# A change to a kernel

A Trainium2 kernel in raw Bass for eight cores. Each change is traced through the code before it is run; then its result is given, and at the end why.

## The inputs

From the reference program:

~~~python
kernel_name = 'mk_vit_tower_cls_d1_tok_img768_r4_4e0fca'
~~~

The reference program's inputs, by name, type and shape, before any split over the cores:

~~~text
x: float32 [64, 224, 224, 3]
cls_tok: float32 [1, 1, 192]
L0_tok_W: float32 [192, 768]
L0_tok_b: float32 [192]
L0_tok_cls_token: float32 [1, 1, 192]
L0_tok_pos_embed: float32 [1, 197, 192]
L0_attn_W_attn: float32 [192, 576]
L0_attn_b_attn: float32 [576]
L0_attn_W_proj: float32 [192, 192]
L0_attn_b_proj: float32 [192]
L0_ffn_phi: float32 [64, 16, 192]
L0_ffn_ln_g: float32 [64, 192]
L0_ffn_ln_b: float32 [64, 192]
L0_ffn_w1: float32 [64, 192, 384]
L0_ffn_b1: float32 [64, 384]
L0_ffn_w2: float32 [64, 384, 192]
L0_ffn_b2: float32 [64, 192]
~~~

## The kernel

This version passes the check below. Parts that the changes do not touch are left out, as marked.

~~~python
from contextlib import ExitStack
import concourse.bass as bass
from concourse import mybir
F32 = mybir.dt.float32
F32R = mybir.dt.float32r
ALU = mybir.AluOpType
ACT = mybir.ActivationFunctionType
AX = mybir.AxisListType
def vit_tower(
    nc: bass.Bass,
    xT_in: bass.AP,
    WT_in: bass.AP,
# ... lines 13 to 25 left out
):
    B, _, KC, TOK = xT_in.shape
    EMB = WT_in.shape[2]
    TT = TOK // 2
# ... lines 30 to 36 left out
    SJ = phiT_in.shape[2]
    SLOTS = 128 * SJ
# ... lines 39 to 47 left out
    PAIRS = NX // 2
    NW = 6
    OWN = 4
    QUARTERS = 4
    REST = EMB - 128
    YW = EMB + 1
    GE = NX // SJ
    GX = 2 * GE
    WIDE = 3 * HID
    DEN_BLOCKS = (-(-2 * TOK // 32), -(-TOK // 32))
    assert TOK == 2 * TT and REST == 64 and GE % 2 == 0 and EMB == 2 * FC
    assert GE * NPX == 128 and B * NPX == 128 and B == 8
    ctx = ExitStack()
    with ctx:
        def sb(name, shape, dtype=F32):
            return ctx.enter_context(nc.sbuf_tensor(name, shape, dtype))
        def sbp(phase, name, shape, dtype=F32):
            return phase.enter_context(nc.sbuf_tensor(name, shape, dtype))
        def sem(name):
            return ctx.enter_context(nc.semaphore(name))
        def wait_past(eng, signal, value):
            if value > 0:
                eng.wait_ge(signal, value)
        ctx.enter_context(nc.allow_non_contiguous_dma(reason="rows of a token's features or of a patch"))
        ct_d = nc.dram_tensor("combine_scratch", (B, 128, SJ * TOK), F32, kind="Internal").ap()
        ps = ctx.enter_context(nc.psum_tensor("ps", [128, 8, 512], F32))
        ident = sb("ident", [128, 128])
        minus_half = sb("minus_half", [128, 32])
        eps_ln = sb("eps_ln", [128, 8])
        spare = sb("spare", [128, 1])
        gT = sb("gT", [128, 3, PAIRS])
        bT = sb("bT", [128, 3, PAIRS])
        b1T = sb("b1T", [128, HC, NX])
        wbuf = [sb("wbuf0", [128, 2 * WIDE]), sb("wbuf1", [128, max(2 * KC * TOK, 2 * WIDE)])]
        wbuf += [sb(f"wbuf{u}", [128, 2 * WIDE]) for u in range(2, OWN)]
        h2_all = sb("h2_all", [TT, B, 2, EMB])
        ein = [sb(f"ein{g}", [128, GX * YW]) for g in range(QUARTERS)]
        ones = sb("ones", [TT, 128])
        xs = sb("xs", [128, SJ, EMB])
        LT_all = [sb(f"LT{u}", [128, SJ, TOK]) for u in range(2)]
        Td_all = [sb(f"Td{u}", [128, SJ, TOK]) for u in range(2)]
        tok_part = sb("tok_part", [128, TOK])
        tok_max = sb("tok_max", [TT, 2])
        tok_bc = sb("tok_bc", [128, TOK])
        tok_diag = sb("tok_diag", [TT, 2, TT])
        phase_a = ExitStack()
        ctx.enter_context(phase_a)
        wqk = sbp(phase_a, "wqk", [LOADED, 2, GROUPS, 128])
        wv = sbp(phase_a, "wv", [LOADED, 2, EMB])
        posb = sbp(phase_a, "posb", [LOADED, 2, EMB])
        h = sbp(phase_a, "h", [TT, 2, EMB])
        xn1 = sbp(phase_a, "xn1", [LOADED, 2, EMB])
        qk_twice = sbp(phase_a, "qk_twice", [128, 2, GROUPS, TOK])
        q_high = sbp(phase_a, "q_high", [128, GROUPS, TOK], F32R)
        xn1T = sbp(phase_a, "xn1T", [FC + 1, 2, TOK])
        bproj = sbp(phase_a, "bproj", [LOADED, EMB])
        mask = sbp(phase_a, "mask", [TT, CAUS])
        WT = wbuf[0][:, WIDE:WIDE + KC * EMB].rearrange("p (k e) -> p k e", k=KC)
        wproj = sbp(phase_a, "wproj", [128, GROUPS, EMB])
        phiT = sbp(phase_a, "phiT", [FC, 2, SJ, 128])
        rest_sign = sbp(phase_a, "rest_sign", [128, 1])
        phisum = sbp(phase_a, "phisum", [FC, 2, NPX])
        phirs = sbp(phase_a, "phirs", [FC, 2, NPX])
        parity = sbp(phase_a, "parity", [128, 1])
        xT = [wbuf[1][:, u * KC * TOK:(u + 1) * KC * TOK].rearrange("p (k t) -> p k t", k=KC) for u in range(2)]
        hb = sbp(phase_a, "hb", [TT, 2, EMB])
        st1 = sbp(phase_a, "st1", [TT, 2, 6])
        mv1 = sbp(phase_a, "mv1", [TT, 2, 2])
        ve1 = sbp(phase_a, "ve1", [TT, 2])
        rs1 = sbp(phase_a, "rs1", [TT, 2])
        qT = sbp(phase_a, "qT", [128, GROUPS, TOK], F32R)
        k_high = sbp(phase_a, "k_high", [128, GROUPS, TOK], F32R)
        k_rest = sbp(phase_a, "k_rest", [128, GROUPS, TOK], F32R)
        vaug = sbp(phase_a, "vaug", [TT, 2, HEADS, 2 * HS])
# ... lines 122 to 129 stand in the diff
        mv2 = sbp(phase_a, "mv2", [TT, 2, 2])
        ve2 = sbp(phase_a, "ve2", [TT, 2])
        rs2 = sbp(phase_a, "rs2", [TT, 2])
        xn2_all = sbp(phase_a, "xn2", [TT, 4, EMB + 1])
        def LT(i):
            return LT_all[i % 2]
        def Td(i):
            return Td_all[i % 2]
        def xn2(i):
            return xn2_all[:, 2 * (i % 2):2 * (i % 2) + 2, :]
        xn2T = sbp(phase_a, "xn2T", [FC, 2, TOK])
        slot_max = sbp(phase_a, "slot_max", [128, SJ])
        E = sbp(phase_a, "E", [TT, 2, SLOTS])
        rz = sbp(phase_a, "rz", [128, SJ])
        w_loaded = [sem(f"w_loaded{u}") for u in range(NW)]
        x_loaded = [sem(f"x_loaded{u}") for u in range(2)]
        WT_loaded = sem("WT_loaded")
        pos_loaded = sem("pos_loaded")
        wqk_loaded = sem("wqk_loaded")
        wv_loaded = sem("wv_loaded")
        phi_loaded = sem("phi_loaded")
        wproj_loaded = sem("wproj_loaded")
        cols_loaded = sem("cols_loaded")
        bproj_loaded = sem("bproj_loaded")
        pool_set = sem("pool_set")
        ident_set = sem("ident_set")
        mask_set = sem("mask_set")
        dve_set = sem("dve_set")
        ps_set = sem("ps_set")
        parity_ready = sem("parity_ready")
        rest_sign_ready = sem("rest_sign_ready")
        posb_ready = sem("posb_ready")
        phisq_ready = sem("phisq_ready")
        phisum_ready = sem("phisum_ready")
        phieps_ready = sem("phieps_ready")
        phirs_ready = sem("phirs_ready")
        phin_ready = sem("phin_ready")
        phisq = E[0:FC, :, :].rearrange("p c (j q) -> p c j q", j=SJ)
        posadd = xn1[:, :, :]
        def load_x(eng, i):
            eng.dma_start(xT[i % 2], xT_in[i]).then_inc(x_loaded[i % 2], 16)
        def load_w(eng, p):
            eng.dma_start(wbuf[p % NW][:, 0:2 * WIDE], w12_in[p]).then_inc(w_loaded[p % NW], 16)
        def setup_sp(sp):
            load_x(sp, 0)
            sp.dma_start(posb[:, :, :], pos_in).then_inc(pos_loaded, 16)
            sp.dma_start(wqk[:, :, :, :], Wqk_in).then_inc(wqk_loaded, 16)
            sp.dma_start(phiT[:, :, :, :], phiT_in).then_inc(phi_loaded, 16)
            load_x(sp, 1)
            sp.dma_start(wproj[:, :, :], W_proj).then_inc(wproj_loaded, 16)
        def setup_act(act):
            act.dma_start(WT[:, :, :], WT_in).then_inc(WT_loaded, 16)
            act.dma_start(posadd, tok_in).then_inc(pos_loaded, 16)
            act.dma_start(wv[:, :, :], Wv_in).then_inc(wv_loaded, 16)
            act.dma_start(bproj[:, :], b_proj).then_inc(bproj_loaded, 16)
            for dst, src in ((gT, gT_in), (bT, bT_in), (b1T, b1T_in)):
                act.dma_start(dst[:, :, :], src).then_inc(cols_loaded, 16)
        def setup_pool(pool):
            pool.memset(ident[:, :], 0.0).then_inc(pool_set, 1)
            pool.memset(minus_half[:, :], -0.5).then_inc(pool_set, 1)
            pool.memset(eps_ln[:, :], EPS).then_inc(pool_set, 1)
            pool.memset(mask[:, :], 0.0).then_inc(pool_set, 1)
            pool.memset(ones[:, :], 1.0).then_inc(pool_set, 1)
            pool.wait_ge(pool_set, 5)
            pool.affine_select(out=ident[:, :], in_=ident[:, :], compare_op=ALU.not_equal, fill=1.0,
                               base=0, pattern=[[-1, 128]], channel_multiplier=1).then_inc(ident_set, 1)
            for c in (0, 2):
                m = mask[:, c * TT:(c + 1) * TT]
                pool.affine_select(out=m, in_=m, compare_op=ALU.is_ge, fill=FAR, base=0,
                                   pattern=[[-1, TT]], channel_multiplier=1).then_inc(mask_set, 1)
        def setup_phi_pool(pool):
            pool.wait_ge(phieps_ready, 1)
            pool.tensor_tensor(phirs[:, :, :].rearrange("f c p -> f (c p)"),
                               phisum[:, :, :].rearrange("f c p -> f (c p)"),
                               minus_half[0:FC, :], ALU.pow).then_inc(phirs_ready, 1)
        def setup_dve(dve):
            dve.memset(ps[:, 0:5, 192:512], 1.0).then_inc(ps_set, 1)
            dve.memset(vaug[:, :, :, :], 1.0)
            dve.memset(xn1T[FC:FC + 1, 0, :], 1.0)
            dve.memset(xn2_all[:, :, EMB:], 1.0).then_inc(dve_set, 1)
            dve.wait_ge(ident_set, 1)
            dve.tensor_reduce(parity[:, :], ident[:, :].rearrange("p (s u r) -> p s u r", s=4, u=2)[:, :, 1, :],
                              AX.XY, ALU.add).then_inc(parity_ready, 1)
            dve.wait_ge(parity_ready, 1)
            dve.tensor_scalar(rest_sign[:, :], parity[:, :], -2.0, 1.0, ALU.mult, ALU.add).then_inc(rest_sign_ready, 1)
            dve.wait_ge(pos_loaded, 32)
            dve.tensor_tensor(posb[0:TT, :, :], posb[0:TT, :, :], posadd[0:TT, :, :], ALU.add).then_inc(posb_ready, 1)
        def setup_norms_act(act):
            act.wait_ge(phi_loaded, 16)
            for c in range(2):
                act.activation(phisq[:, c, :, :], phiT[:, c, :, :], ACT.Square).then_inc(phisq_ready, 1)
        def setup_norms_dve(dve):
            dve.wait_ge(phisq_ready, 2)
            for c in range(2):
                dve.tensor_reduce(phisum[:, c, :], phisq[:, c, :, :].rearrange("f j (p n) -> f p j n", p=NPX),
                                  AX.XY, ALU.add).then_inc(phisum_ready, 1)
            dve.wait_ge(phisum_ready, 2)
            dve.tensor_scalar(phisum[:, :, :], phisum[:, :, :], EPS_NORM, None, ALU.add).then_inc(phieps_ready, 1)
        def setup_phi_dve(dve):
            dve.wait_ge(phirs_ready, 1)
            for c in range(2):
                v_ = phiT[:, c, :, :].rearrange("f j (p n) -> f j p n", p=NPX)
                dve.tensor_tensor(v_, v_, phirs[:, c, :].unsqueeze(1).unsqueeze(3).broadcast_to([FC, SJ, NPX, GE]),
                                  ALU.mult).then_inc(phin_ready, 1)
        Z_ready = sem("Z_ready")
        h_ready = sem("h_ready")
        hb_ready = sem("hb_ready")
        st1_ready = sem("st1_ready")
        mv1_ready = sem("mv1_ready")
        ve1_ready = sem("ve1_ready")
        rs1_ready = sem("rs1_ready")
        xn1_ready = sem("xn1_ready")
        xn1T_ready = sem("xn1T_ready")
        xn1T_copied = sem("xn1T_copied")
        qk_ready = sem("qk_ready")
        qk_spread = sem("qk_spread")
        q_high_ready = sem("q_high_ready")
        q_split = sem("q_split")
        k_high_ready = sem("k_high_ready")
        k_split = sem("k_split")
        v_ready = sem("v_ready")
        v_copied = sem("v_copied")
        S_ready = sem("S_ready")
        S_masked = sem("S_masked")
        mn_ready = sem("mn_ready")
        P_ready = sem("P_ready")
        PT_ready = sem("PT_ready")
        PT_copied = sem("PT_copied")
        O_ready = sem("O_ready")
        rden_ready = sem("rden_ready")
        dcol_ready = sem("dcol_ready")
        rcol_ready = sem("rcol_ready")
        den_moved = sem("den_moved")
        onT_ready = sem("onT_ready")
        proj_ready = sem("proj_ready")
        h2_ready = sem("h2_ready")
        st2_ready = sem("st2_ready")
        mv2_ready = sem("mv2_ready")
        ve2_ready = sem("ve2_ready")
        rs2_ready = sem("rs2_ready")
        xn2_ready = sem("xn2_ready")
        xn2T_ready = sem("xn2T_ready")
        xn2T_copied = sem("xn2T_copied")
# ... lines 273 to 278 stand in the diff
        tdiag_ready = sem("tdiag_ready")
        tbc_ready = sem("tbc_ready")
        tbc_copied = sem("tbc_copied")
        U_ready = sem("U_ready")
        CT_ready = sem("CT_ready")
        Td_first_ready = sem("Td_first_ready")
        Td_ready = sem("Td_ready")
        TdT_ready = sem("TdT_ready")
        E_ready = sem("E_ready")
        CT_stored = [sem(f"CT_stored{u}") for u in range(2)]
        Xs_ready = sem("Xs_ready")
        rz_ready = sem("rz_ready")
        xs_ready = sem("xs_ready")
        ein_loaded = [sem(f"ein_loaded{g}") for g in range(QUARTERS)]
        smax_last_ready = sem("smax_last_ready")
        Td_last_ready = sem("Td_last_ready")
        TdT_last_ready = sem("TdT_last_ready")
        E_last_ready = sem("E_last_ready")
        LAST = B - 1
        LAST_TURN_BANK = (5, 0, 1, 2)
        def seg(bank, width=TOK):
            return ps[:, bank, 0:2 * width].rearrange("p (c t) -> p c t", c=2)
        def embed_bank(i):
            return 6 if i == 1 else 4
        def weigh_bank(i, j):
            return 3 if j < 2 else 0 if i == LAST else 4
        def keep_busy(pe, bank, times):
            for _ in range(times):
                pe.matmul(ps[:, bank, 0:128], ident[:, :], ident[:, :], start=True, stop=True)
        class pe_att:
            @staticmethod
            def embed(pe, i, t):
                if t == 0:
                    if i == 0:
                        pe.wait_ge(ps_set, 1)
                        pe.wait_ge(WT_loaded, 16)
                    pe.wait_ge(x_loaded[i % 2], (i // 2 + 1) * 16)
                    if i >= 2:
                        pe.wait_ge(v_copied, i)
                for k in range(KC):
                    mm = pe.matmul(ps[0:TT, embed_bank(i), t * EMB:(t + 1) * EMB], xT[i % 2][:, k, t * TT:(t + 1) * TT],
                                   WT[:, k, :], start=(k == 0), stop=(k == KC - 1))
                if t == 1:
                    mm.then_inc(Z_ready, 1)
            @staticmethod
            def turn(pe, i, src, bank, ready, done):
                if i == 0:
                    pe.wait_ge(ident_set, 1)
                pe.wait_ge(ready, i + 1)
                for t in range(2):
                    for c in range(2):
                        mm = pe.transpose(ps[0:FC, bank, c * TOK + t * TT:c * TOK + (t + 1) * TT],
                                          src[0:TT, t, c * FC:(c + 1) * FC], ident[0:TT, 0:TT])
                mm.then_inc(done, 1)
            @staticmethod
            def qk(pe, i, j):
                if j == 0:
                    if i == 0:
                        pe.wait_ge(wqk_loaded, 16)
                    pe.wait_ge(xn1T_copied, i + 1)
                    wait_past(pe, v_copied, i)
                o = ps[:, 4 + j // 2, (j % 2) * TOK:(j % 2 + 1) * TOK]
                for c in range(2):
                    n = FC + 1 - c
                    mm = pe.matmul(o, wqk[0:n, c, j, :], xn1T[0:n, c, :], start=(c == 0), stop=(c == 1))
                mm.then_inc(qk_ready, 1)
            @staticmethod
            def v(pe, i):
                if i == 0:
                    pe.wait_ge(wv_loaded, 16)
                for t in range(2):
                    for c in range(2):
                        n = FC + 1 - c
                        mm = pe.matmul(ps[0:TT, 4, t * EMB:(t + 1) * EMB], xn1T[0:n, c, t * TT:(t + 1) * TT],
                                       wv[0:n, c, :], start=(c == 0), stop=(c == 1))
                mm.then_inc(v_ready, 1)
            @staticmethod
            def scores(pe, i, j):
# ... lines 357 to 363 left out
                for lo, n, qs in ((0, TE, slice(0, TT)), (TE, TOK, slice(TT, TOK))):
                    for k, keys in enumerate((k_high, k_rest)):
# ... lines 366 to 383 left out
            def weigh(pe, i, part, embedded):
                pe.wait_ge(PT_copied, i * GROUPS + 2 + part)
                pe.wait_ge(v_copied, i + 1)
                if part == 0:
                    wait_past(pe, LT_copied, 4 * i)
                elif i < LAST:
                    pe.wait_ge(qk_spread, embedded)
                    wait_past(pe, E_ready, 2 * i - 1)
                for j in ((0, 1), (2,))[part]:
                    o = ps[:, weigh_bank(i, j), (j % 2) * TOK:(j % 2 + 1) * TOK].rearrange("p (c t) -> p c t", c=2)
# ... lines 394 to 401 left out
            def proj(pe, i):
                if i == 0:
                    pe.wait_ge(wproj_loaded, 16)
                pe.wait_ge(onT_ready, 2 * (i + 1))
# ... lines 406 to 410 left out
        class act_att:
            @staticmethod
            def turn(act, i, dst, bank, ready, done):
                act.wait_ge(ready, i + 1)
                act.activation(dst[0:FC, :, :], ps[0:FC, bank, 0:2 * TOK].rearrange("p (c t) -> p c t", c=2),
# ... lines 416 to 448 left out
                               ps[0:TT, 0:3, 0:HG * TT],
                               ACT.Copy).then_inc(PT_copied, 1)
        def layernorm_stats(dve, i, src, st, mv, src_ready, st_ready, mv_ready):
            dve.wait_ge(src_ready, i + 1)
            for t in range(2):
                s_ = dve.bn_stats(st[:, t, :], src[:, t, :])
            s_.then_inc(st_ready, 1)
            dve.wait_ge(st_ready, i + 1)
            dve.memset(spare[:, :], 0.0)
            for t in range(2):
                s_ = dve.bn_aggr(mv[:, t, :], st[:, t, :])
            s_.then_inc(mv_ready, 1)
        class dve_att:
            @staticmethod
            def embed(dve, i):
                dve.wait_ge(Z_ready, i + 1)
                wait_past(dve, hb_ready, i)
                if i == 0:
                    dve.wait_ge(posb_ready, 1)
                dve.tensor_tensor(h[:, :, :], ps[0:TT, embed_bank(i), 0:2 * EMB].rearrange("p (t e) -> p t e", t=2),
                                  posb[0:TT, :, :], ALU.add).then_inc(h_ready, 1)
                layernorm_stats(dve, i, h, st1, mv1, h_ready, st1_ready, mv1_ready)
            @staticmethod
            def norm1(dve, i):
                dve.wait_ge(rs1_ready, i + 1)
                wait_past(dve, xn1T_ready, i)
                for t in range(2):
                    s_ = dve.tensor_scalar(xn1[0:TT, t, :], h[:, t, :], mv1[:, t, 0:1], rs1[:, t:t + 1],
                                           ALU.subtract, ALU.mult)
                s_.then_inc(xn1_ready, 1)
            @staticmethod
            def spread(dve, i, part):
                first, second = ([u * HS + r % HS for r in range(2 * HS)] for u in range(2))
                if part == 0:
                    dve.wait_ge(qk_ready, i * GROUPS + 2)
                    for j, rows_ in ((0, first), (1, second)):
                        dve.stream_shuffle(qk_twice[:, :, j, :], seg(4), rows_)
                else:
                    dve.wait_ge(qk_ready, i * GROUPS + 3)
                    for qk, rows_ in ((0, first), (1, second)):
                        m = dve.stream_shuffle(qk_twice[:, qk, 2, :], ps[:, 5, 0:TOK], rows_)
                    m.then_inc(qk_spread, 1)
            @staticmethod
            def k(dve, i):
                wait_past(dve, S_ready, i * GROUPS)
                dve.wait_ge(q_high_ready, i + 1)
                dve.scalar_tensor_tensor(out=qT[:, :, :], in0=qk_twice[:, 0, :, :], scalar=parity[:, 0:1],
                                         in1=q_high[:, :, :], op0=ALU.mult, op1=ALU.add).then_inc(q_split, 1)
                dve.wait_ge(k_high_ready, i + 1)
                dve.tensor_tensor(k_rest[:, :, :], qk_twice[:, 1, :, :], k_high[:, :, :], ALU.subtract
                                  ).then_inc(k_split, 1)
            @staticmethod
            def softmax(dve, i, j):
                n = i * GROUPS + j + 1
                s = S[:, HG * j:HG * (j + 1), :]
                dve.wait_ge(S_ready, n)
                if n == 1:
                    dve.wait_ge(mask_set, 2)
                wait_past(dve, PT_ready, i * GROUPS)
                dve.scalar_tensor_tensor(out=s[:, :, 0:TT],
                                         in0=ps[0:TT, 0:HG, 0:TT],
                                         scalar=-SCALE, in1=mask[:, 0:TT].unsqueeze(1).broadcast_to([TT, HG, TT]),
                                         op0=ALU.mult, op1=ALU.add).then_inc(S_masked, 1)
                dve.scalar_tensor_tensor(out=s[:, :, TT:],
                                         in0=ps[0:TT, 0:HG, TE:TE + TOK],
                                         scalar=-SCALE, in1=mask[:, TT:].unsqueeze(1).broadcast_to([TT, HG, TOK]),
                                         op0=ALU.mult, op1=ALU.add).then_inc(S_masked, 1)
                dve.wait_ge(S_masked, 2 * n)
                for t in range(2):
                    m = dve.tensor_reduce(mn[:, t, HG * j:HG * (j + 1)], s[:, :, t * TT:(2 * t + 1) * TT], AX.X,
                                          ALU.min)
                m.then_inc(mn_ready, 1)
            @staticmethod
            def weigh(dve, i, part):
                js = (slice(0, 2), slice(2, 3))[part]
# ... lines 524 to 529 stand in the diff
                dve.tensor_scalar(rcol[part][:, :], den[part][:, :, HS], 1e-30, None, ALU.max).then_inc(dcol_ready, 1)
                dve.wait_ge(dcol_ready, n)
                dve.reciprocal(rcol[part][:, :], rcol[part][:, :]).then_inc(rcol_ready, 1)
                dve.wait_ge(rcol_ready, n)
                dve.transpose(rden[part][:, :, :], rcol[part][:, :].unsqueeze(2).broadcast_to([128, blocks, 32])
                              ).then_inc(rden_ready, 1)
                dve.wait_ge(rden_ready, n)
                wait_past(dve, proj_ready, i)
                dve.tensor_tensor(onT[:, js, :].rearrange("p j t -> p (j t)"), ps[:, bank, 0:width],
                                  rden[part][:, :, :].rearrange("p b c -> p (b c)")[:, 0:width],
                                  ALU.mult).then_inc(onT_ready, 1)
            @staticmethod
            def resid(dve, i):
                dve.wait_ge(proj_ready, i + 1)
                dve.wait_ge(hb_ready, i + 1)
                dve.tensor_tensor(h2_all[:, i, :, :], ps[0:TT, 3, 0:2 * EMB].rearrange("p (t e) -> p t e", t=2),
                                  hb[:, :, :], ALU.add).then_inc(h2_ready, 1)
                layernorm_stats(dve, i, h2_all[:, i, :, :], st2, mv2, h2_ready, st2_ready, mv2_ready)
            @staticmethod
            def norm2(dve, i):
                dve.wait_ge(rs2_ready, i + 1)
                wait_past(dve, Xs_ready, (i - 1) * 4)
                for t in range(2):
                    s_ = dve.tensor_scalar(xn2(i)[:, t, 0:EMB], h2_all[:, i, t, :], mv2[:, t, 0:1], rs2[:, t:t + 1],
                                           ALU.subtract, ALU.mult)
                s_.then_inc(xn2_ready, 1)
        def pool_rstd(pool, i, mv, ve, rs, mv_ready, ve_ready, rs_ready, reader):
            pool.wait_ge(mv_ready, i + 1)
            pool.tensor_tensor(ve[:, :], mv[:, :, 1], eps_ln[0:TT, 0:2], ALU.add).then_inc(ve_ready, 1)
            pool.wait_ge(ve_ready, i + 1)
            wait_past(pool, reader, i)
            pool.tensor_tensor(rs[:, :], ve[:, :], minus_half[0:TT, 0:2], ALU.pow).then_inc(rs_ready, 1)
        def logits_bank(i, k):
            return k if i == B - 1 else (6, 7, 5, 3)[k]
        def tokmax_bank(i):
            return 7 if i == B - 1 else 4 if i == B - 2 else 5
        class pe_moe:
            @staticmethod
            def logits(pe, i, k):
                if k == 0:
                    if i == 0:
                        pe.wait_ge(phin_ready, 2)
                    pe.wait_ge(xn2T_copied, i + 1)
                    if i < B - 1:
                        wait_past(pe, xs_ready, i * 4)
                if k == 3 and i < LAST:
                    pe.wait_ge(S_masked, (i + 2) * GROUPS * 2)
                for j in (2 * k, 2 * k + 1):
                    for c in range(2):
                        mm = pe.matmul(ps[:, logits_bank(i, k), (j % 2) * TOK:(j % 2 + 1) * TOK], phiT[:, c, j, :],
                                       xn2T[:, c, :], start=(c == 0), stop=(c == 1))
                mm.then_inc(LT_ready, 1)
            @staticmethod
            def tokmax_turn(pe, i):
                pe.wait_ge(tpart_ready, i + 1)
                if i < LAST:
                    pe.wait_ge(E_ready, 2 * i + 1)
                for t in range(2):
                    mm = pe.transpose(ps[0:TT, tokmax_bank(i), t * 128:(t + 1) * 128], tok_part[:, t * TT:(t + 1) * TT],
                                      ident[:, :])
                mm.then_inc(tpartT_ready, 1)
            @staticmethod
            def tokmax_spread(pe, i):
                pe.wait_ge(tdiag_ready, i + 1)
                for t in range(2):
                    mm = pe.matmul(ps[:, tokmax_bank(i), 256 + t * TT:256 + (t + 1) * TT], ones[:, :], tok_diag[:, t, :],
                                   start=True, stop=True)
                mm.then_inc(tbc_ready, 1)
            @staticmethod
            def shifted_turn(pe, i, embedded):
                pe.wait_ge(Td_first_ready, i + 1)
                pe.wait_ge(Td_ready, 2 * (i + 1))
                pe.wait_ge(LT_copied, (i + 1) * 4)
                pe.wait_ge(qk_spread, embedded)
                for t in range(2):
                    for j in range(SJ):
# ... lines 606 to 609 left out
            def last_turn(pe, k):
                pe.wait_ge(Td_last_ready, k + 1)
                for t in range(2):
                    for u in range(2):
                        mm = pe.transpose(ps[0:TT, LAST_TURN_BANK[k], (2 * t + u) * 128:(2 * t + u + 1) * 128],
                                          Td(LAST)[:, 2 * k + u, t * TT:(t + 1) * TT], ident[:, :])
                mm.then_inc(TdT_last_ready, 1)
            @staticmethod
            def dispatch(pe, i, k):
                if i == LAST:
# ... lines 620 to 622 left out
                if k >= 2 or i == LAST:
                    pe.wait_ge(xs_ready, i * 4 + k - 1)
                for j in (2 * k, 2 * k + 1):
                    for t in range(2):
                        mm = pe.matmul(ps[:, 6 + k % 2, (j % 2) * (EMB + 1):(j % 2 + 1) * (EMB + 1)],
                                       E[:, t, j * 128:(j + 1) * 128], xn2(i)[:, t, :],
                                       start=(t == 0), stop=(t == 1))
                mm.then_inc(Xs_ready, 1)
        class act_moe:
            @staticmethod
            def logits(act, i, k):
                act.wait_ge(LT_ready, i * 4 + k + 1)
                if k == 0:
                    wait_past(act, U_ready, i - 1)
                    wait_past(act, tpart_ready, i - 1)
                act.activation(LT(i)[:, 2 * k:2 * k + 2, :], seg(logits_bank(i, k)), ACT.Copy).then_inc(LT_copied, 1)
            @staticmethod
            def spread(act, i):
                act.wait_ge(tbc_ready, i + 1)
                wait_past(act, U_ready, i)
                act.activation(tok_bc[:, :], ps[:, tokmax_bank(i), 256:256 + TOK], ACT.Copy).then_inc(tbc_copied, 1)
            @staticmethod
            def combine(act, i):
                act.wait_ge(U_ready, i + 1)
                act.activation(Td(i)[:, :, :], Td(i)[:, :, :], ACT.Exp).then_inc(CT_ready, 1)
            @staticmethod
            def dispatch(act, i):
                wait_past(act, Xs_ready, i * 4)
                for t in range(2):
                    act.wait_ge(TdT_ready, 2 * i + t + 1)
                    act.activation(E[:, t, :], ps[0:TT, 4 + 2 * t:6 + 2 * t, :].rearrange("p k n -> p (k n)"),
                                   ACT.Exp).then_inc(E_ready, 1)
            @staticmethod
            def last_dispatch(act, k):
                act.wait_ge(TdT_last_ready, k + 1)
                act.wait_ge(Xs_ready, LAST * 4)
                act.activation(E[:, :, 2 * k * 128:2 * (k + 1) * 128],
                               ps[0:TT, LAST_TURN_BANK[k], :].rearrange("p (t n) -> p t n", t=2),
                               ACT.Exp).then_inc(E_last_ready, 1)
            @staticmethod
            def rows(act, i, k):
                act.wait_ge(rz_ready, i * 4 + k + 1)
                o = seg(6 + k % 2, EMB + 1)
                for u in range(2):
                    j = 2 * k + u
                    if u == 0:
                        wait_past(act, ein_loaded[k], i * 16)
                    x_ = act.activation(xs[:, j, :], o[:, u, 0:EMB], ACT.Copy, scale=rz[:, j:j + 1])
                x_.then_inc(xs_ready, 1)
        SLOT_PARTS = (slice(0, SJ // 2), slice(SJ // 2, 3 * SJ // 4), slice(3 * SJ // 4, SJ))
        class dve_moe:
            @staticmethod
            def slotmax(dve, i, part):
                js = SLOT_PARTS[part]
                dve.wait_ge(LT_copied, i * 4 + 2 + part)
                dve.tensor_reduce(slot_max[:, js], LT(i)[:, js, :], AX.X, ALU.max).then_inc(smax_ready, 1)
            @staticmethod
            def shift(dve, i, part):
                js = SLOT_PARTS[part]
                dve.wait_ge(smax_ready, 3 * i + part + 1)
                wait_past(dve, TdT_ready, 2 * (i - 1))
                wait_past(dve, CT_stored[i % 2], i // 2 * 16)
                dve.tensor_tensor(Td(i)[:, js, :], LT(i)[:, js, :],
                                  slot_max[:, js].unsqueeze(2).broadcast_to([128, js.stop - js.start, TOK]),
                                  ALU.subtract).then_inc(Td_ready, 1)
            @staticmethod
            def last_shift(dve, k):
                js = slice(2 * k, 2 * k + 2)
                dve.wait_ge(LT_copied, LAST * 4 + k + 1)
                dve.tensor_reduce(slot_max[:, js], LT(LAST)[:, js, :], AX.X, ALU.max).then_inc(smax_last_ready, 1)
                dve.wait_ge(smax_last_ready, k + 1)
                if k == 0:
                    dve.wait_ge(CT_stored[LAST % 2], LAST // 2 * 16)
                dve.tensor_tensor(Td(LAST)[:, js, :], LT(LAST)[:, js, :],
                                  slot_max[:, js].unsqueeze(2).broadcast_to([128, 2, TOK]),
                                  ALU.subtract).then_inc(Td_last_ready, 1)
# ... lines 699 to 706 stand in the diff
                dve.tensor_reduce(tok_max[:, :], ps[0:TT, tokmax_bank(i), 0:256].rearrange("p (t n) -> p t n", t=2), AX.X,
                                  ALU.max).then_inc(tmax_ready, 1)
                dve.wait_ge(tmax_ready, i + 1)
                for t in range(2):
                    d = dve.tensor_scalar(tok_diag[:, t, :], ident[0:TT, 0:TT], tok_max[:, t:t + 1], None,
                                          ALU.mult)
                d.then_inc(tdiag_ready, 1)
            @staticmethod
            def dispatch(dve, i, k):
                n = i * 4 + k + 1
                dve.wait_ge(Xs_ready, n)
                dve.reciprocal(rz[:, 2 * k:2 * k + 2], seg(6 + k % 2, EMB + 1)[:, :, EMB]).then_inc(rz_ready, 1)
        PE_ORDER = ["a.s0", "a.v", "n.x3", "a.s1", "e.embed0", "m.turn2", "e.embed1", "a.s2", "m.l0", "m.l1", "m.l2",
                    "m.l3", "e.turn1", "a.p0", "e.q0", "e.q1", "e.q2", "a.p1", "m.dturn", "a.w0", "a.p2", "m.tokmax",
                    "m.x0", "a.w1", "m.x1", "m.spread", "a.proj", "m.x2"]
        ACT_ORDER = ["a.s0", "m.turn2", "a.s1", "m.l0", "m.l1", "m.l2", "m.l3", "e.turn1", "a.p0", "a.s2", "a.p1",
                     "m.dturn", "a.p2", "e.qk", "m.spread", "m.x0", "m.x1", "m.x2", "e.v", "m.combine", "m.x3"]
        DVE_ORDER = ["a.s0", "n.x3", "m.norm2", "a.s1", "e.embed", "a.s2", "e.norm1", "m.slot0", "m.slot1", "m.slot2",
                     "m.shift1", "e.spread0", "m.shift2", "e.spread1", "m.tokpart", "a.weigh0", "m.tokmax", "a.weigh1",
                     "m.x0", "e.k", "a.proj", "m.x1", "m.x2"]
        PE_LAST = ["a.s0", "a.v", "n.x3", "a.s1", "m.turn2", "a.s2", "m.l0", "a.p0", "m.l1", "a.p1", "m.l2",
                   "m.l3", "a.p2", "a.w0", "a.w1", "m.dturn", "m.x0", "m.x1", "a.proj", "m.x2", "m.x3", "z.turn2",
                   "z.l0", "z.l1", "m.tokmax", "z.d0", "z.l2", "z.x0", "z.d1", "m.spread", "z.l3", "z.x1", "z.d2",
                   "z.d3", "z.x2"]
        ACT_LAST = ["a.s0", "m.turn2", "a.s1", "m.l0", "a.p0", "a.s2", "m.l1", "a.p1",
                    "m.l2", "m.l3", "a.p2", "m.dturn", "m.x0", "m.x1", "m.x2", "z.turn2", "m.x3", "z.l0", "z.l1",
                    "z.d0", "z.l2", "z.x0", "z.d1", "m.spread", "z.l3", "z.x1", "z.d2", "z.d3", "z.x2", "z.x3"]
        DVE_LAST = ["a.s0", "n.x3", "m.norm2", "a.s1", "a.s2", "m.slot0", "m.slot1", "m.shift1", "m.slot2",
                    "m.shift2", "a.weigh0", "a.weigh1", "m.x0", "m.x1", "a.proj", "m.x2", "z.norm2", "m.x3",
                    "m.tokpart", "z.c0", "z.c1", "m.tokmax", "z.c2", "z.x0", "z.c3", "z.x1"]
        def run_pe(pe, i, parts, order=PE_ORDER):
            for s in order:
                if s[0] == "z":
                    run_pe(pe, i + 1, "m", ["m" + s[1:]])
                if s[0] == "n" and i >= 2:
                    run_pe(pe, i - 1, "m", ["m" + s[1:]])
                if s[0] not in parts:
                    continue
                if s == "e.turn1" and i == -1:
                    keep_busy(pe, 7, 15)
                if s == "e.q0" and i == -1:
                    keep_busy(pe, 7, 4)
                if s == "a.s0" and i == 0:
                    pe_att.embed(pe, 1, 0)
                    pe_att.embed(pe, 1, 1)
                    keep_busy(pe, 7, 6)
                if s == "a.p1" and i == 0:
                    keep_busy(pe, 7, 6)
                if s == "a.p2" and i == 0:
                    keep_busy(pe, 7, 8)
                if s in ("e.embed0", "e.embed1"):
                    if i != 0:
                        pe_att.embed(pe, i + 1, int(s[7]))
                elif s == "e.turn1":
                    wait_past(pe, LT_copied, 4 * (i - 1) + 3)
                    pe_att.turn(pe, i + 1, xn1, 5, xn1_ready, xn1T_ready)
                elif s in ("e.q0", "e.q1", "e.q2"):
                    pe_att.qk(pe, i + 1, int(s[3]))
                elif s == "a.v":
                    pe_att.v(pe, i)
                elif s in ("a.s0", "a.s1", "a.s2"):
                    pe_att.scores(pe, i, int(s[3]))
                elif s in ("a.p0", "a.p1", "a.p2"):
                    pe_att.probs_turn(pe, i, int(s[3]))
                elif s in ("a.w0", "a.w1"):
                    pe_att.weigh(pe, i, int(s[3]), min(i + 2, B))
                elif s == "a.proj":
                    pe_att.proj(pe, i)
                elif s == "m.turn2":
                    if i < B:
                        wait_past(pe, tbc_copied, i - 1)
                    pe_att.turn(pe, i - 1, xn2(i - 1), 5, xn2_ready, xn2T_ready)
                elif s[:3] == "m.l":
                    pe_moe.logits(pe, i - 1, int(s[3]))
                elif s == "m.tokmax":
# ... lines 782 to 866 left out
        def pool_combine(pool, i):
            pool.wait_ge(tbc_copied, i + 1)
            pool.wait_ge(LT_copied, (i + 1) * 4)
            if i == LAST:
# ... lines 871 to 873 left out
            for j in range(0, SJ, 2):
                u_ = pool.tensor_tensor(Td(i)[:, j:j + 2, :], LT(i)[:, j:j + 2, :],
                                        tok_bc[:, :].unsqueeze(1).broadcast_to([128, 2, TOK]),
                                        ALU.subtract)
            u_.then_inc(U_ready, 1)
        def pool_shift(pool, i):
# ... lines 880 to 883 left out
            pool.tensor_tensor(Td(i)[:, js, :], LT(i)[:, js, :],
                               slot_max[:, js].unsqueeze(2).broadcast_to([128, js.stop - js.start, TOK]),
                               ALU.subtract).then_inc(Td_first_ready, 1)
        def run_pool(pool, i, parts):
            if "e" in parts:
                pool_rstd(pool, i + 1, mv1, ve1, rs1, mv1_ready, ve1_ready, rs1_ready, xn1_ready)
            if "m" in parts:
                pool_shift(pool, i - 1)
                if i < LAST:
# ... lines 893 to 920 left out
        BATCHES = [range(0, 4), range(4, GE)] + [range(j * GE, (j + 1) * GE) for j in range(1, SJ)]
# ... lines 922 to 935 left out
        CT_all = [sb(f"CT_all{i}", [128, SJ, TOK]) for i in range(STORED)] + [Td(i) for i in range(STORED, B)]
        cys = [e[:, :].rearrange("q (i u f) -> q i u f", i=B, u=2)
               for e in [sb("cys0", [128, GX * YW])] + ein[0:QUARTERS - 1]]
        b2q = sb("b2q", [128, SJ, EMB])
# ... lines 940 to 1031 left out
        class dve_expert:
# ... lines 1033 to 1045 left out
            def norm(dve, n):
                dve.wait_ge(ers_ready, next(g for g, ns in enumerate(BATCHES) if n in ns) + 1)
# ... lines 1048 to 1050 left out
            def turned(dve, p):
# ... lines 1052 to 1088 left out
        def combine_pe(pe, n, i, js):
            for t in range(2):
                for j in js:
                    if t == 0:
                        pe.wait_ge(biased, j + 1)
                    mm = pe.matmul(ps[0:TT, combine_bank(n) + t, 0:YW], CT_all[i][:, j, t * TT:(t + 1) * TT],
                                   cys[j // 2][:, i, j % 2, :], start=(j == 0), stop=(j == SJ - 1))
            if js.stop == SJ:
# ... lines 1097 to 1108 left out
        with nc.Block() as blk:
            @blk.sync
            def _(sp):
# ... lines 1112 to 1151 left out
                for n, i in enumerate(COMBINED):
# ... lines 1153 to 1157 left out
            def _(pe):
# ... lines 1159 to 1163 left out
                pe_moe.dispatch(pe, LAST, 3)
                pe.wait_ge(E_last_ready, 4)
                pe.wait_ge(tbc_copied, LAST)
                for p in range(0, PAIRS, 2):
# ... lines 1168 to 1171 left out
                    if p == 4:
                        pe_moe.tokmax_spread(pe, LAST)
# ... lines 1174 to 1182 left out
                    if p == 2:
                        pe.wait_ge(Y_copied, 2)
                        pe_moe.tokmax_turn(pe, LAST)
                pe_expert.outputs(pe, PAIRS - 1)
                for n, i in enumerate(COMBINED):
# ... lines 1188 to 1191 left out
                    if n < 4:
# ... lines 1193 to 1196 left out
                        combine_pe(pe, n, i, range(SJ - 2))
                    else:
                        if n == 4:
                            for m in range(4):
                                combine_pe(pe, m, COMBINED[m], range(SJ - 2, SJ))
                        pe.wait_ge(out_ready, n - 3)
                        combine_pe(pe, n, i, range(SJ))
            @blk.scalar
            def _(act):
# ... lines 1206 to 1210 left out
                for p in range(PAIRS):
                    if p == 4:
                        act_moe.spread(act, LAST)
# ... lines 1214 to 1217 left out
            def _(dve):
# ... lines 1219 to 1227 left out
                dve_moe.dispatch(dve, LAST, 2)
                dve_expert.turned(dve, 0)
                dve_moe.dispatch(dve, LAST, 3)
                for n in range(2, 4):
                    dve_expert.norm(dve, n)
                dve_expert.turned(dve, 1)
# ... lines 1234 to 1239 left out
                for p in range(0, PAIRS, 2):
                    for n in range(p + 2, min(p + 4, PAIRS)):
                        dve_expert.turned(dve, n)
                    if p == 2:
                        dve_moe.tokpart(dve, LAST)
# ... lines 1245 to 1253 left out
                    if p == 2:
                        dve_moe.tokmax(dve, LAST)
# ... lines 1256 to 1263 left out
                dve_expert.bias(dve, SJ - 2)
                dve_expert.bias(dve, SJ - 1)
                for n, i in enumerate(COMBINED):
                    combine_dve(dve, n, i)
            @blk.gpsimd
            def _(pool):
# ... lines 1270 to 1274 left out
                pool_combine(pool, LAST - 1)
                pool_rstd_rows(pool, 3)
                pool_combine(pool, LAST)
# ... lines 1278 to 1284 left out
def lay_out(inputs):
# ... lines 1286 to 1300 left out
    def columns(a, part):
        a = np.asarray(a)
        return a.T.reshape(a.shape[1] // part, part, a.shape[0]).transpose(1, 0, 2)
    wa = np.asarray(inputs['L0_attn_W_attn'])
    by_head = np.arange(2 * emb).reshape(2, 3, 4, emb // 12)
    blocks = np.stack([by_head[0, 0:2], by_head[1, 0:2], by_head[:, 2]]).transpose(0, 2, 1, 3).reshape(-1)
# ... lines 1307 to 1317 left out
    bqk = np.asarray(inputs['L0_attn_b_attn'])[blocks]
# ... lines 1319 to 1322 left out
    shared = {
# ... lines 1324 to 1326 left out
        'Wqk': with_bias(columns(wa[:, blocks].T, HALF), bqk).reshape(LOADED, emb // HALF, 3, ROWS),
# ... lines 1328 to 1359 left out
~~~

## The check

Each version is built for the chip and then run in the instruction-level simulator with its race detector on. The run must end, and the outputs must be finite and agree with the reference within bounds. A version can fail by a data race, a semaphore race, a deadlock, NaN or inf, wrong values, a read of memory that it has not written, or a refusal by the build. The simulator fills memory that was never written with NaN and refuses most reads of bytes that still belong to an earlier tile.

## Change 1, to the kernel above

~~~diff
--- before.py
+++ after.py
@@ -122,8 +122,10 @@
         S = sbp(phase_a, "S", [TT, HEADS, CAUS])
         mn = sbp(phase_a, "mn", [TT, 2, HEADS])
         PT = sbp(phase_a, "PT", [TT, 3, HEADS, TT])
-        den = [sbp(phase_a, f"den{part}", [128, blocks, 32]) for part, blocks in enumerate(DEN_BLOCKS)]
-        rden = [sbp(phase_a, f"rden{part}", [128, blocks, 32]) for part, blocks in enumerate(DEN_BLOCKS)]
+        turned = [sbp(phase_a, f"turned{part}", [128, 2, blocks, 32]) for part, blocks in enumerate(DEN_BLOCKS)]
+        den, rden = [t_[:, 0, :, :] for t_ in turned], [t_[:, 1, :, :] for t_ in turned]
+        tok_four = turned[0][:, :, :, :].rearrange("p u b c -> p (u b c)")[:, 0:SJ // 2 * TOK].rearrange(
+            "p (j t) -> p j t", j=SJ // 2)
         rcol = [sbp(phase_a, f"rcol{part}", [128, blocks]) for part, blocks in enumerate(DEN_BLOCKS)]
         onT = sbp(phase_a, "onT", [128, GROUPS, TOK])
         st2 = sbp(phase_a, "st2", [TT, 2, 6])
@@ -273,6 +275,8 @@
         LT_ready = sem("LT_ready")
         LT_copied = sem("LT_copied")
         smax_ready = sem("smax_ready")
+        tfour_ready = sem("tfour_ready")
+        ttwo_ready = sem("ttwo_ready")
         tpart_ready = sem("tpart_ready")
         tpartT_ready = sem("tpartT_ready")
         tmax_ready = sem("tmax_ready")
@@ -524,6 +528,8 @@
                 n = 2 * i + part + 1
                 bank, blocks, width = weigh_bank(i, 2 * part), DEN_BLOCKS[part], (js.stop - js.start) * TOK
                 dve.wait_ge(O_ready, n)
+                if part == 0 and i >= 1:
+                    dve.wait_ge(tpart_ready, i)
                 dve.transpose(den[part][:, :, :].rearrange("p b c -> p (b c)"), ps[:, bank, 0:32 * blocks]
                               ).then_inc(den_moved, 1)
                 dve.wait_ge(den_moved, n)
@@ -699,8 +705,15 @@
             @staticmethod
             def tokpart(dve, i):
                 wait_past(dve, tpartT_ready, i)
-                dve.tensor_reduce(tok_part[:, :], LT(i)[:, :, :].rearrange("p j t -> p t j"), AX.X,
-                                  ALU.max).then_inc(tpart_ready, 1)
+                dve.wait_ge(onT_ready, 2 * i + 1)
+                dve.tensor_tensor(tok_four, LT(i)[:, 0:SJ // 2, :], LT(i)[:, SJ // 2:SJ, :], ALU.max
+                                  ).then_inc(tfour_ready, 1)
+                dve.wait_ge(tfour_ready, i + 1)
+                dve.tensor_tensor(tok_four[:, 0:2, :], tok_four[:, 0:2, :], tok_four[:, 2:4, :], ALU.max
+                                  ).then_inc(ttwo_ready, 1)
+                dve.wait_ge(ttwo_ready, i + 1)
+                dve.tensor_tensor(tok_part[:, :], tok_four[:, 0, :], tok_four[:, 1, :], ALU.max
+                                  ).then_inc(tpart_ready, 1)
             @staticmethod
             def tokmax(dve, i):
                 dve.wait_ge(tpartT_ready, i + 1)
~~~

### Trace

1. Hunks, in order.
 - Hunk 1: `den` and `rden` become halves of new tensors `turned0` and `turned1` in `phase_a`. `tok_four` is a view over `turned[0]`, both halves, viewed as `SJ // 2` rows of `TOK`.
 - Hunk 2: new semaphores `tfour_ready` and `ttwo_ready`.
 - Hunk 3: `dve_att.weigh`, part 0 with i >= 1, gains `dve.wait_ge(tpart_ready, i)` before the transpose into `den[0]`.
 - Hunk 4: `tokpart` gains `dve.wait_ge(onT_ready, 2 * i + 1)`. One `tensor_reduce` becomes three `tensor_tensor` max instructions through `tok_four`, and the last increments `tpart_ready`.

2. Does `tok_four` fit in `turned[0]`? `act_moe.dispatch` views two banks, 1024 columns, as one row of `E[:, t, :]`, whose width is `SLOTS = 128 * SJ`, so SJ = 8 and `SJ // 2` = 4. The view needs 4·TOK elements. `turned[0]` holds 2·blocks·32, with blocks = ceil(2·TOK / 32), hence at least 4·TOK. The view is contiguous, so `(u b c)` merges. It fits, and the total of den and rden bytes is unchanged.

3. Are the `den` and `rden` uses still well formed? `den[part][:, :, :].rearrange("p b c -> p (b c)")` covers blocks·32 contiguous elements at u = 0. `den[part][:, :, HS]` gives `[128, blocks]`. `rden[part][:, :, :]` is the u = 1 half. Each indexes an access pattern of three dimensions, with the same shape as before.

4. Are the new operands legal? `LT(i)[:, 0:4, :]` and `LT(i)[:, 4:8, :]` are fp32 SBUF on 128 partitions starting at partition 0, and `tok_four` is as well. Both SBUF inputs start in one quadrant, so the hang rule for differing quadrants, in the Trainium skill's VectorE page, has no A instruction here. The second max writes rows 0:2 over its own first input at identical addresses, with rows 2:4 as the other input. fp32 `tensor_tensor` runs at 1x, so there is no split-half overlap problem.

5. Do the three max instructions see each other's results? VectorE's pipeline drain does not make a same-engine read-after-write safe, per the same skill page. `tfour_ready` rises once per call and is waited at i + 1. `ttwo_ready` does the same. Calls for i = 0, 1, 2 give 1, 2, 3, which match the waits. The maximum over 8 rows equals max of rows j and j+4, then pairs (0,2) and (1,3), then (0,1), so the value is the same as the reduction.

6. Which accesses share `turned[0]`? `weigh(i, 0)` writes `den[0]`, reads it, writes `rden[0]`, and reads it in the multiply that increments `onT_ready`. Part 0 of batch i makes `onT_ready` 2i + 1. `tokpart(i)` waits for exactly that, so it writes over a finished use. Lines 404 and on are a PE reader of `onT`, not of these bytes. In the other direction, `weigh(i, 0)` waits `tpart_ready >= i`, that is, that `tokpart(i - 1)` is complete. Whether this second wait can always be met depends on the order in the DVE queue.

7. Ordinary turns, by hand. In a turn with index i, names beginning with `m.` act on batch i − 1, as the PE code shows: `pe_moe.logits(pe, i - 1, ...)`, and `a.` act on i. `DVE_ORDER` reads `"m.tokpart", "a.weigh0"`.
 - i = 0: `weigh(0, 0)` has no new wait.
 - i = 1: `tokpart(0)` waits `onT_ready >= 1`, met by `weigh(0, 0)` in the earlier turn, and makes `tpart_ready` 1. Then `weigh(1, 0)` waits for 1. It is met.
 - i = 4: `tokpart(3)` waits `onT_ready >= 7`; part 0 of batch 3 gave it. It makes `tpart_ready` 4, and `weigh(4, 0)` waits 4.
 - i = 6: `tokpart(5)` makes `tpart_ready` 6, and `weigh(6, 0)` waits 6.

8. The last turn, i = LAST = 7 (B == 8 is asserted). Its order is `DVE_LAST`: `"a.s0", "n.x3", "m.norm2", "a.s1", "a.s2", "m.slot0", "m.slot1", "m.shift1", "m.slot2", "m.shift2", "a.weigh0", "a.weigh1", "m.x0", "m.x1", "a.proj", "m.x2", "z.norm2", "m.x3", "m.tokpart", ...`. Here `a.weigh0` stands before `m.tokpart`. Can `m.` mean a different batch in this list? `z.` items call `run_pe(pe, i + 1, "m", ...)`, which is batch i = 7, so `m.` is batch 6. The same list holds both `m.norm2` and `z.norm2`, which agrees. The DVE runner itself is among the left-out lines; the printed lists and the PE runner give the meaning of the names.

9. Values at `a.weigh0` in that turn. `weigh(7, 0)` issues `dve.wait_ge(tpart_ready, 7)`. The only printed increment of `tpart_ready` is the last instruction of `tokpart`, one per call. Calls issued so far on the DVE are batches 0 to 5, so the value is 6. The seventh, `tokpart(6)`, sits later in the same instruction stream, behind this very wait. No other engine increments it: ACT waits on it in `act_moe.logits`, PE waits on it in `tokmax_turn`. The DVE sequencer therefore blocks at 6 for ever.

10. Consequences: `onT_ready` stays below 15, so `proj(7)` on PE waits, and `m.x0` on DVE never gives `rz_ready`, so ACT stops in `rows`. Outputs that depend on the later phase are never written. Every schedule reaches this point, since the wait precedes its only producer in one in-order queue. Before the change, `weigh` had no wait on `tpart_ready`, so the same order was harmless.

11. Remaining place: `tokpart(dve, LAST)` at p == 2 in the expert phase writes `tok_four`, which lies in `phase_a`, while `LT_all` and `tok_part` were allocated outside that phase. Tensors such as `CT_all`, `cys0` and `b2q` are allocated afterwards. Whether those lie over `turned0` depends on a close of `phase_a` that is left out. This could be an overlapping write, but the DVE never gets that far.

12. Weighing: the shapes, the value and the ordinary turns hold. The wait in `weigh(7, 0)` for `tpart_ready >= 7`, with `tokpart(6)` behind it in `DVE_LAST`, is certain and comes first. The possible phase overlap is later and unreached. The forecast is a deadlock in the last turn.

Verdict before the run: it deadlocks (chance of passing: 3 in 100).

### Result

The version deadlocked.

~~~text
DeadlockException: Deadlock detected!
simulate(): machine quiescent with 45 timeline(s) still parked — deadlock:
  core 0 I-142: parked on SemWait { wait: SyncWait { sync_type: semaphore, id: 189, ant_name: Some("xs_ready"), wait_mode: sem_ge_imm, wait_value: Some(25), wait_reg: None }, receive_overhead_ns: 0 }
  core 0 I-2148: parked on SemWait { wait: SyncWait { sync_type: semaphore, id: 158, ant_name: Some("onT_ready"), wait_mode: sem_ge_imm, wait_value: Some(16), wait_reg: None }, receive_overhead_ns: 29 }
  core 0 I-3949: parked on SemWait { wait: SyncWait { sync_type: semaphore, id: 188, ant_name: Some("rz_ready"), wait_mode: sem_ge_imm, wait_value: Some(25), wait_reg: None }, receive_overhead_ns: 4 }
[cut]
~~~

## Trying a fix

Steps 9 and 10 found it: `proj(7)` waits for `onT_ready` 16 and `rows(6, 0)` for `rz_ready` 25; the cut list's `xs_ready` 25 follows. `tokpart(6)` must precede `a.weigh0`. Step 11's likely overlap is mended too: batch 7 uses `Td(LAST)`, which outlives `phase_a`.

~~~diff
--- before.py
+++ after.py
@@ -707,11 +707,14 @@
                 wait_past(dve, tpartT_ready, i)
                 dve.wait_ge(onT_ready, 2 * i + 1)
-                dve.tensor_tensor(tok_four, LT(i)[:, 0:SJ // 2, :], LT(i)[:, SJ // 2:SJ, :], ALU.max
+                if i == LAST:
+                    dve.wait_ge(TdT_last_ready, 4)
+                four = Td(i)[:, 0:SJ // 2, :] if i == LAST else tok_four
+                dve.tensor_tensor(four, LT(i)[:, 0:SJ // 2, :], LT(i)[:, SJ // 2:SJ, :], ALU.max
                                   ).then_inc(tfour_ready, 1)
                 dve.wait_ge(tfour_ready, i + 1)
-                dve.tensor_tensor(tok_four[:, 0:2, :], tok_four[:, 0:2, :], tok_four[:, 2:4, :], ALU.max
+                dve.tensor_tensor(four[:, 0:2, :], four[:, 0:2, :], four[:, 2:4, :], ALU.max
                                   ).then_inc(ttwo_ready, 1)
                 dve.wait_ge(ttwo_ready, i + 1)
-                dve.tensor_tensor(tok_part[:, :], tok_four[:, 0, :], tok_four[:, 1, :], ALU.max
+                dve.tensor_tensor(tok_part[:, :], four[:, 0, :], four[:, 1, :], ALU.max
                                   ).then_inc(tpart_ready, 1)
             @staticmethod
@@ -746,6 +749,6 @@
                     "z.d0", "z.l2", "z.x0", "z.d1", "m.spread", "z.l3", "z.x1", "z.d2", "z.d3", "z.x2", "z.x3"]
         DVE_LAST = ["a.s0", "n.x3", "m.norm2", "a.s1", "a.s2", "m.slot0", "m.slot1", "m.shift1", "m.slot2",
-                    "m.shift2", "a.weigh0", "a.weigh1", "m.x0", "m.x1", "a.proj", "m.x2", "z.norm2", "m.x3",
-                    "m.tokpart", "z.c0", "z.c1", "m.tokmax", "z.c2", "z.x0", "z.c3", "z.x1"]
+                    "m.shift2", "m.tokpart", "a.weigh0", "a.weigh1", "m.x0", "m.x1", "a.proj", "m.x2", "z.norm2", "m.x3",
+                    "z.c0", "z.c1", "m.tokmax", "z.c2", "z.x0", "z.c3", "z.x1"]
         def run_pe(pe, i, parts, order=PE_ORDER):
             for s in order:
~~~

`tokpart(6)` follows `m.slot2`, whose wait covers all of `LT(6)`; `onT_ready` is already 14, above 13, so `tpart_ready` reaches 7 before `weigh(7, 0)`. `Td(LAST)` is free between `TdT_last_ready` 4 and `pool_combine(LAST)`, which waits for a `tbc_copied` that depends on this maximum. No space is added. The remaining risk is an unprinted use of `Td(LAST)` or an unprinted DVE constraint. Chance of passing: 87 in 100.

The patched version passed the check.

The run confirms that the deadlock is gone and the outputs agree; the patched version was not run on a chip. Moving `"m.tokpart"` cures the fault and gives up the earlier place of `weigh(7, 0)` in the DVE queue; all three maxima stay. The `Td(LAST)` hunk guesses at the left-out close of `phase_a`. No run tested it alone, so neither the overlap nor its need is proven.

## Why change 1 failed

A wait cannot stand before its only producer on one in-order queue. The rule comes from the code: `DVE_LAST` puts `"a.weigh0"` ahead of `"m.tokpart"`, the reverse of `DVE_ORDER`. Before the change the same order was harmless, because `den[0]` and `rden[0]` shared no bytes with `tokpart`, and `weigh` had no wait on `tpart_ready`. A chip would hang too (not run).

The trace in hindsight. The forecast was right, by the right cause. Steps 8 and 9 decided it, and both hold. Step 10 named the `onT_ready` and `rz_ready` stalls, and the message shows both; the DVE's own wait on `tpart_ready` is not in its printed part. Step 8 inferred the batch numbering, because the DVE runner is left out; the parked values bear it out. Step 11's doubt, `tok_four` written by `tokpart(LAST)` after later tensors are allocated, was never reached. The patched version does not have that write: for `i == LAST` the intermediate maxima go into `Td(LAST)`. Whether the bytes really overlap stays open, as the close of `phase_a` is left out.

To carry over. When a shared buffer brings a wait on another step of the same queue, check every order list, the last turn's included, for the producer standing ahead of the wait. Where the order flips, either move the producer ahead or recompute the counts of the waits in both directions.
